# A change to a kernel

A Trainium2 kernel in raw Bass. Each change is traced through the code before it is run; then its result is given, and at the end why.

## The inputs

From the reference program:

~~~python
kernel_name = 'mk_early_fusion_d2_tok_img256_r4_ecc6dc'
~~~

The reference program's inputs, by name, type and shape:

~~~text
x: float32 [8, 1, 1024, 64]
txt: float32 [8, 32, 64]
L0_tok_d_gamma_batched: float32 [1024, 1024]
L0_tok_Wq: float32 [64, 64]
L0_tok_bq: float32 [64]
L0_tok_Wk: float32 [64, 64]
L0_tok_bk: float32 [64]
L0_tok_Wv: float32 [64, 64]
L0_tok_bv: float32 [64]
L0_tok_Wo: float32 [64, 64]
L0_tok_bo: float32 [64]
L0_tok_prelu_a: float32 []
L0_attn_qkv_w: float32 [64, 192]
L0_attn_qkv_b: float32 [192]
L0_attn_proj_w: float32 [64, 64]
L0_attn_proj_b: float32 [64]
L0_attn_rpb_table: float32 [127, 8]
L0_ffn_gate_w: float32 [64, 16]
L0_ffn_gate_b: float32 [16]
L0_ffn_w1: float32 [16, 64, 128]
L0_ffn_b1: float32 [16, 128]
L0_ffn_w2: float32 [16, 128, 64]
L0_ffn_b2: float32 [16, 64]
L0_ffn_gamma: float32 [64]
L0_ffn_beta: float32 [64]
L1_attn_Wq: float32 [64, 64]
L1_attn_Wkv: float32 [128, 64]
L1_attn_Wproj: float32 [64, 64]
L1_attn_bproj: float32 [64]
L1_ffn_ln1_w: float32 [64]
L1_ffn_ln2_w: float32 [64]
L1_ffn_wq: float32 [64, 64]
L1_ffn_wk: float32 [32, 64]
L1_ffn_wv: float32 [32, 64]
L1_ffn_wo: float32 [64, 64]
L1_ffn_router_w: float32 [8, 64]
L1_ffn_w1: float32 [8, 170, 64]
L1_ffn_w2: float32 [8, 64, 170]
L1_ffn_w3: float32 [8, 170, 64]
~~~

## The kernel

This version passes the check below. Parts that the changes do not touch are left out, as marked.

~~~python
from contextlib import ExitStack
import numpy as np
import concourse.bass as bass
from concourse import mybir
F32 = mybir.dt.float32
BF16 = mybir.dt.bfloat16
U32 = mybir.dt.uint32
ALU = mybir.AluOpType
ACT = mybir.ActivationFunctionType
AX = mybir.AxisListType
P = 128
B = 8
TX = 1024
TT = 32
N = TX + TT
C = 64
NT = 9
FULL = 8
NPAD = NT * P
BANK = 512
# ... lines 21 to 28 left out
    def sb(self, name, shape, dt=F32):
        return self.ctx.enter_context(self.nc.sbuf_tensor(f"{self.stage}_{name}", shape, dt, side=self.side))
# ... lines 31 to 92 left out
    parts = const["early"].get((no + 1, who), {})
# ... lines 94 to 116 left out
def at_least(eng, sem, value):
    if not isinstance(value, int) or value > 0:
        eng.wait_ge(sem, value)
# ... lines 120 to 133 left out
def token_mix(nc, a, const, ps, h_out):
# ... lines 135 to 138 left out
    ACC, SIDE = (4, 5), 6
    with ExitStack() as ctx:
        nm = Names(nc, ctx, const, "mix")
# ... lines 142 to 159 left out
        S = dict(zip(names, nm.sems(*names)))
# ... lines 161 to 212 left out
        def _(pe):
# ... lines 214 to 239 left out
            def y_turn(b, par):
# ... lines 241 to 259 left out
            def weigh(b, i):
# ... lines 261 to 264 left out
                pe.wait_ge(S["g_made"], n + 1)
# ... lines 266 to 315 left out
        def _(act):
# ... lines 317 to 319 left out
            def x_turned(b):
                at_least(act, S["v_mm"], b)
                act.wait_ge(S["xt_mm"], b + 1)
                act.activation(xT[:, :], ps[:, SIDE, :], ACT.Identity).then_inc(S["xt_cp"], 1)
            def projected(b, par):
                act.wait_ge(S["q_mm"], b + 1)
                at_least(act, S["s_mm"], (b - 1) * nt)
                act.activation(q[:, par, :], ps[:, SIDE, :], ACT.Identity, bias=bqk[:, 0:1]).then_inc(S["q_made"], 1)
                act.wait_ge(S["k_mm"], b + 1)
                act.activation(k[:, par, :, :], ps[:, SIDE:SIDE + 2, :], ACT.Identity, bias=bqk[:, 1:2]).then_inc(S["k_made"], 1)
            def end(b, par):
                act.wait_ge(S["pv_mm"], (b + 1) * nt)
                at_least(act, S["y_act"], b)
                act.activation(y[:, :], ps[:, ACC[par], :], ACT.Identity, bias=bo[:, 0:1]).then_inc(S["y_cp"], 1)
# ... lines 334 to 354 left out
            act.activation(wf[:, V0:V0 + C], ps[:, 4, 0:C], ACT.Identity).then_inc(S["wv_cp"], 1)
            act.activation(bv[:, :], ps[:, 4, C:2 * C], ACT.Identity).then_inc(S["wv_cp"], 1)
# ... lines 357 to 364 left out
        def _(dve):
# ... lines 366 to 373 left out
            def activate(b, par):
                dve.wait_ge(S["y_cp"], b + 1)
# ... lines 376 to 378 left out
                dve.scalar_tensor_tensor(yact[:, :], y[:, :], 0.0, neg[:, :], ALU.max, ALU.add).then_inc(S["y_act"], 1)
            def step(b, par, first, last):
                for i in range(nt):
# ... lines 382 to 384 left out
                    dve.tensor_tensor(g[:, 2 * (n % 2):2 * (n % 2) + 2, :], ps[:, 2 * (n % 2):2 * (n % 2) + 2, :],
                                      gamT[:, i, :].rearrange("p (r n) -> p r n", r=2), ALU.mult).then_inc(S["g_made"], 1)
# ... lines 387 to 410 left out
def ln_scale(dve, stats, var, rstd, sq, sems, k, n):
    var_made, root_made, rstd_made = sems
    dve.tensor_scalar(var[:, 0:n], stats[:, 0:n, 1], LN_EPS, None, ALU.add).then_inc(var_made, 1)
    dve.wait_ge(root_made, k + 1)
    dve.reciprocal(rstd[:, 0:n], sq[:, 0:n]).then_inc(rstd_made, 1)
def heads_prep(nc, a, const, ps, h_in, qt_d, kt_d, v_d, vt_d):
    H, D = 8, 8
    R = 64
    with ExitStack() as ctx:
        nm = Names(nc, ctx, const, "pre")
        h = nm.sb("h", [P, 2, NT, C])
        bst = nm.sb("bst", [P, NT, 6])
        stats = nm.sb("stats", [P, NT, 2])
# ... lines 424 to 453 left out
        def parts(x, m, slot0, n, step=1):
# ... lines 455 to 469 left out
        def measure(dve, b, par):
# ... lines 471 to 480 left out
            dve.tensor_scalar(var[:, :], stats[:, :, 1], LN_EPS, None, ALU.add).then_inc(var_made, 1)
# ... lines 482 to 620 left out
        def _(act):
            enter(act, const, "act")
            act.wait_ge(ones_set, 7)
            def copy_turned(b, chunks=range(3)):
                at_least(act, qkv_mm, b * NB)
                for c in chunks:
                    n = min(4, NT - 4 * c) * P
                    act.wait_ge(xt_mm, b * 3 + c + 1)
                    act.activation(xT[0:C, 4 * c * P:4 * c * P + n], ps[0:C, c, 0:n], ACT.Identity).then_inc(xt_cp, 1)
# ... lines 630 to 643 left out
            def copy_keys(b, par, u):
                at_least(act, k_out, (b - 1) * 16)
                act.wait_ge(qt_mm, b * 9 + 2 * u + 2)
                act.activation(kT[:, par, u, 0:TX], ps[:, (2 * u + 1) % 3, :].bitcast(BF16), ACT.Identity).then_inc(kt_cp, 1)
# ... lines 648 to 753 left out
def attend_causal(nc, a, const, ps, qt_d, kt_d, v_d, vt_d, o_d):
# ... lines 755 to 785 left out
    with ExitStack() as ctx:
        nm = Names(nc, ctx, const, stage)
# ... lines 788 to 982 left out
        def _(act):
# ... lines 984 to 993 left out
            def step(it, last):
                def out_third(u, t):
# ... lines 996 to 998 left out
                    act.activation(o[:, u % 2, t * TH:(t + 1) * TH], ps[:, 7, 0:TH], ACT.Identity).then_inc(o_cp, 1)
# ... lines 1000 to 1063 left out
def attend_heads(nc, a, const, ps, qt_d, kt_d, v_d, vt_d, o_d, corner):
# ... lines 1065 to 1086 left out
    with ExitStack() as ctx:
        nm = Names(nc, ctx, const, stage)
# ... lines 1089 to 1314 left out
        def _(act):
            enter(act, const, "act")
            def step(it, last):
                def out_third(u, t):
# ... lines 1319 to 1321 left out
                    act.activation(o[:, u % 2, t * TH:(t + 1) * TH], ps[:, 7, 0:TH], ACT.Identity).then_inc(o_cp, 1)
# ... lines 1323 to 1347 left out
        def _(dve):
# ... lines 1349 to 1352 left out
            def turned(k):
                u = k % U
                for w in range(QT):
                    bank = ps[:, 4 + side.index(("turn", 1, w)) % MRING, :].bitcast(BF16)
                    dve.wait_ge(t_mm, k * QT + w + 1)
                    if w == 0:
                        add = dve.tensor_tensor(qT[:, u, 0:TX], qT[:, u, 0:TX], bank[:, :], ALU.add)
                    else:
                        for s in range(2):
                            add = dve.tensor_tensor(qT[half(s), u, TX:N], qT[half(s), u, TX:N],
                                                    bank[half(s), s * TT:(s + 1) * TT], ALU.add)
                    add.then_inc(t_cp, 1)
# ... lines 1365 to 1400 left out
def project(nc, a, const, ps, stage, heads, D, o_d, w_in_d, bias_d, res_d, h_out, least=None):
# ... lines 1402 to 1405 left out
    with ExitStack() as ctx:
        nm = Names(nc, ctx, const, stage)
# ... lines 1408 to 1417 left out
        S = dict(zip(("w_in", "b_made", "sum_made", "ot_mm", "den_made", "rden_made", "att_made", "xt_mm", "xt_cp", "y_mm",
                      "hn_made"),
                     nm.sems("w_in", "b_made", "sum_made", "ot_mm", "den_made", "rden_made", "att_made", "xt_mm", "xt_cp",
                             "y_mm", "hn_made")))
# ... lines 1422 to 1426 left out
        PAIRS = FULL // 2
# ... lines 1428 to 1430 left out
        parts = ((0, C), (C, HR))
# ... lines 1432 to 1480 left out
        def _(pool):
            enter(pool, const, "pool")
            def add_parts(b, par):
                sums_in(pool, b)
                at_least(pool, S["ot_mm"], b - 1)
                pool.tensor_tensor(osum[:, par, :], o[:, b % OB, 0, :], o[:, b % OB, 1, :], ALU.add).then_inc(S["sum_made"], 1)
                pool.wait_ge(S["sum_made"], b + 1)
            def add_bias(b):
                x = b % RB
                rows_in(pool, b)
                pool.tensor_tensor(res[:, x, 0:FULL, :], res[:, x, 0:FULL, :], bias[:, :].unsqueeze(1)
                                   .broadcast_to([P, FULL, C]), ALU.add).then_inc(S["b_made"], 1)
                pool.wait_ge(S["b_made"], b * 2 + 1)
                pool.tensor_tensor(res[0:TT, x, FULL, :], res[0:TT, x, FULL, :], bias[0:TT, :], ALU.add)\
# ... lines 1495 to 1508 left out
        def _(pe):
# ... lines 1510 to 1521 left out
            def turn(b, par):
                at_least(pe, S["xt_cp"], b * 2)
                for m in range(PAIRS):
                    if m in (0, PAIRS - 1):
# ... lines 1526 to 1531 left out
            def back(b, par):
                at_least(pe, S["hn_made"], b * 2)
                pe.wait_ge(S["xt_cp"], b * 2 + 1)
                for m in range(PAIRS):
# ... lines 1536 to 1539 left out
                pe.matmul(ps[0:TT, Y, PAIRS * C:(PAIRS + 1) * C], xT[0:C, par, BANK:BANK + TT], w[0:C, :], start=True, stop=True)\
# ... lines 1541 to 1551 left out
        def _(act):
            enter(act, const, "act")
            load(act, 2)
            for b in range(B):
# ... lines 1556 to 1560 left out
                act.activation(xT[:, par, 0:BANK], ps[:, XT, :], ACT.Identity).then_inc(S["xt_cp"], 1)
                act.wait_ge(S["xt_mm"], b * 2 + 2)
                act.activation(xT[0:C, par, BANK:BANK + TT], ps[0:C, XT + 1, 0:TT], ACT.Identity).then_inc(S["xt_cp"], 1)
        @block.vector
        def _(dve):
# ... lines 1566 to 1587 left out
            def back(b, par):
# ... lines 1589 to 1595 left out
                dve.tensor_tensor(hn[:, par, 0:FULL, :].rearrange("p (m s) c -> p s m c", s=2),
                                  ps[:, Y:Y + 2, 0:PAIRS * C].rearrange("p s (m c) -> p s m c", c=C),
                                  res[:, b % RB, 0:FULL, :].rearrange("p (m s) c -> p s m c", s=2), ALU.add).then_inc(S["hn_made"], 1)
                dve.tensor_tensor(hn[0:TT, par, FULL, :], ps[0:TT, Y, PAIRS * C:(PAIRS + 1) * C], res[0:TT, b % RB, FULL, :], ALU.add)\
# ... lines 1600 to 1607 left out
                    early(dve, const, "dve", 0)
                if b >= B - 2:
                    early(dve, const, "dve", b - B + 3)
            back(B - 1, (B - 1) % 2)
        yield ready
MT = 6
MN = MT * P
MK = B * N // MN
EN = MN // 2
def relu_units(nc, a, const, ps, stage, h_in, h_out, gate_w, gate_b, w1_d, b1_d, w2_d, b2_d, wg_d):
# ... lines 1618 to 1628 stand in the diff
    use_no = {(n, j): i for i, (_, n, j) in enumerate(uses)}
    with ExitStack() as ctx:
        nm = Names(nc, ctx, const, stage)
        w1 = nm.sb("w1", [P, E * P])
        w0 = nm.sb("w0", [P, E * P])
        gw = nm.sb("gw", [P, 2, E])
        g0 = nm.sb("g0", [P, 2, E])
        w2 = nm.sb("w2", [P, E, C])
        iota = nm.sb("iota", [P, E])
        gb = nm.sb("gb", [P, 2, C])
        b2 = nm.sb("b2", [P, 2, C])
# ... lines 1640 to 1642 left out
        stats = nm.sb("stats", [P, MT, 2])
# ... lines 1644 to 1648 left out
        x1 = nm.sb("x1", [P, XT, EN])
        lg = nm.sb("lg", [P, MT, E])
        m8 = nm.sb("m8", [P, MT, 8])
        i8 = nm.sb("i8", [P, MT, 8], U32)
        idx = nm.sb("idx", [P, MT, 2])
        gap = nm.sb("gap", [P, MT, E])
        ex = nm.sb("ex", [P, MT, E])
        eq = nm.sb("eq", [P, 2, MT, E])
        mask = nm.sb("mask", [P, MT, E])
        top = nm.sb("top", [P, MT, E])
        tot = nm.sb("tot", [P, 2, MT])
        wt = nm.sb("wt", [P, MT, E])
        wT = nm.sb("wT", [P, 2, EN])
# ... lines 1662 to 1667 stand in the diff
        bst2 = nm.sb("bst2", [P, MT, 6])
        stats2 = nm.sb("stats2", [P, MT, 2])
        var2 = nm.sb("var2", [P, MT])
        rstd2 = nm.sb("rstd2", [P, MT])
        cen2 = nm.sb("cen2", [P, MT, C])
        ln = nm.sb("ln", [P, 3, MT, C])
        res = nm.sb("res", [P, MT, C])
# ... lines 1675 to 1681 stand in the diff
        gate_sem = nm.sems(*(f"gate_in{i}" for i in range(RING)))
        block = const["block"]
        def halves(s):
            return slice(s * C, (s + 1) * C)
        def at(step, offset):
            j, rest = divmod(step - offset, PAIRS)
            return j if rest == 0 and 0 <= j < MK else None
        def side_parts(step, parts):
            for name, part in parts:
                j = at(step, place[name])
                if j is not None:
                    part(j)
        def rows_of(d, k, s):
            return d[bass.ds(k * MN + s * EN, EN), :].rearrange("(t p) c -> p t c", p=P)
# ... lines 1696 to 1706 left out
        def stats_(dve, j):
            par = j % 2
            arrived(dve, h_sem, j, par, 2)
            for t in range(MT):
                st = dve.bn_stats(bst[:, t, :], h[:, par, t, :])
            st.then_inc(S["st_made"], 1)
        def aggregate(dve, j):
            par = j % 2
            dve.wait_ge(S["st_made"], j + 1)
            for t in range(MT):
                st = dve.bn_aggr(stats[:, t, :], bst[:, t, :])
            st.then_inc(S["agg_made"], 1)
            dve.wait_ge(S["agg_made"], j + 1)
            dve.tensor_scalar(var[:, :], stats[:, :, 1], LN_EPS, None, ALU.add).then_inc(S["var_made"], 1)
            at_least(dve, S["xn_made"], j)
            dve.tensor_tensor(cen[:, :, :], h[:, par, :, :], stats[:, :, 0:1].broadcast_to([P, MT, C]), ALU.subtract)\
                .then_inc(S["cen_made"], 1)
        def norm(dve, j):
            dve.wait_ge(S["rstd_made"], j + 1)
            dve.wait_ge(S["cen_made"], j + 1)
            if j >= 2:
                dve.wait_ge(S["side_mm"], use_no["t0", j - 2] + 1)
            dve.tensor_tensor(xm[:, j % 2, :, 1:C], cen[:, :, 1:C], rstd[:, :].unsqueeze(2).broadcast_to([P, MT, C - 1]), ALU.mult)\
                .then_inc(S["xm_made"], 1)
        def fetch(sp):
            load(sp, 0, 0)
            load(sp, 1, 1)
            for r in (0, C):
                sp.dma_start(w1[r + 1:r + C, :], w1_d[1:C, :]).then_inc(S["w_in"], 16)
                sp.dma_start(w1[r:r + 1, :], b1_d).then_inc(S["w_in"], 16)
# ... lines 1737 to 1739 left out
        def first_stats(dve):
            stats_(dve, 0)
# ... lines 1742 to 1748 left out
        def _(sp):
# ... lines 1750 to 1757 left out
            sp.dma_start(w2[:, :, :], w2_d.rearrange("(i p) c -> p i c", p=P)).then_inc(S["rows_in"], 16)
            for s in range(2):
                sp.dma_start(b2[s * E:(s + 1) * E, s, :], b2_d).then_inc(S["rows_in"], 16)
# ... lines 1761 to 1768 left out
            def gates_out(j):
                sp.wait_ge(S["side_read"], use_no["w_turn", j] + 1)
                at_least(sp, S["gx_made"], (j - 1) * PAIRS)
                sp.dma_start(wg_d[j % 2], wT[0:2 * E, j % 2, :]).then_inc(S["w_out"], 16)
            def gates_in(m):
                j, q = divmod(m, PAIRS)
                sp.wait_ge(S["w_out"], 16 * (j + 1))
                at_least(sp, S["gx_made"], m - RING + 1)
                for s in range(2):
                    src = wg_d[j % 2, s * E + 2 * q:s * E + 2 * q + 2, :].rearrange("e n -> (e n)")
                    sp.dma_start(gate[halves(s), m % RING, :, :].rearrange("p e n -> p (e n)"),
                                 src.rearrange("(o x) -> o x", o=1).broadcast_to([C, 2 * EN])).then_inc(gate_sem[m % RING], 16)
            end_rows(0)
            for step in range(FIRST, LAST):
# ... lines 1783 to 1787 left out
                j = at(step, -12 - 2 * PAIRS)
# ... lines 1789 to 1799 left out
        def _(pool):
            enter(pool, const, "pool")
            for blank in (gw[:, :, :], g0[:, :, :], b2[:, :, :], wT[:, :, :]):
# ... lines 1803 to 1814 left out
            def root(j):
# ... lines 1816 to 1820 left out
                if j >= XN:
                    pool.wait_ge(S["side_read"], use_no["y_turn", j - XN] + 1)
                pool.tensor_tensor(xn[:, j % XN, :, :], cen[:, :, :], rstd[:, :].unsqueeze(2).broadcast_to([P, MT, C]), ALU.mult)\
                    .then_inc(S["xn_made"], 1)
            def end_root(j):
                pool.wait_ge(S["var2_made"], j + 1)
                pool.tensor_tensor(rstd2[:, :], var2[:, :], half[:, :], ALU.pow).then_inc(S["rstd2_made"], 1)
            def scale(j):
# ... lines 1829 to 1832 left out
                pool.tensor_tensor(ln[:, 2, :, :], ln[:, 1, :, :], gb[:, 1, :].unsqueeze(1).broadcast_to([P, MT, C]),
                                   ALU.add).then_inc(S["beta_made"], 1)
# ... lines 1835 to 1837 left out
                pool.tensor_tensor(res[:, :, :], ln[:, 2, :, :], hb[:, :, :], ALU.add).then_inc(S["res_made"], 1)
# ... lines 1839 to 1844 left out
            for s in range(2):
                cols = slice(s * E * P // 2, (s + 1) * E * P // 2)
                pool.tensor_tensor(w1[:, cols], w1[:, cols], w0[:, cols], ALU.subtract).then_inc(S["w_made"], 1)
                pool.wait_ge(S["w_made"], s + 1)
            pool.wait_ge(S["vec_in"], 32)
            parts = (("root", lambda j: root(j) if j > 0 else None), ("end_root", end_root), ("scale", scale))
            for step in range(FIRST, LAST):
                if step == N_PAIRS - PAIRS + 3:
# ... lines 1853 to 1856 left out
        def _(pe):
            enter(pe, const, "pe")
            def side_free(name, j):
                at_least(pe, S["side_read"], use_no[name, j])
            def t0(j):
                pe.wait_ge(S["xm_made"], j + 1)
                side_free("t0", j)
                for t in range(MT // 2):
                    mm = pe.transpose(ps[:, SIDE, t * P:(t + 1) * P],
                                      xm[:, j % 2, 2 * t:2 * t + 2, :].rearrange("p s c -> p (s c)"), const["eye"][:, :])
                mm.then_inc(S["side_mm"], 1)
            def logits(j):
                side_free("logits", j)
                for t in range(MT // 2):
                    mm = pe.matmul(ps[:, SIDE, t * 2 * E:(t + 1) * 2 * E], x1[:, j % XT, t * P:(t + 1) * P],
                                   gw[:, :, :].rearrange("p s e -> p (s e)"), start=True, stop=True)
                mm.then_inc(S["side_mm"], 1)
            def w_turn(j):
                pe.wait_ge(S["wt_made"], j + 1)
                side_free("w_turn", j)
                for t in range(MT // 2):
                    mm = pe.transpose(ps[0:2 * E, SIDE, t * P:(t + 1) * P],
                                      wt[:, 2 * t:2 * t + 2, :].rearrange("p s e -> p (s e)"), const["eye"][:, :])
                mm.then_inc(S["side_mm"], 1)
            def y_turn(j):
                pe.wait_ge(S["y_cp"], j + 1)
                side_free("y_turn", j)
                for t in range(MT // 2):
                    mm = pe.transpose(ps[:, SIDE, t * P:(t + 1) * P], y[:, t * P:(t + 1) * P], const["eye"][:, :])
                mm.then_inc(S["side_mm"], 1)
            def up(m):
                pe.wait_ge(S["gx_made"], m + 1)
                for i in range(2):
# ... lines 1890 to 1898 stand in the diff
                if q == 0:
# ... lines 1900 to 1911 stand in the diff
                if step == place["t0"]:
                    pe.wait_ge(S["ones_set"], 1)
                if step == place["logits"]:
                    pe.wait_ge(S["gw_made"], 1)
                if step == -1:
                    pe.wait_ge(S["w_made"], 2)
                if step == 0:
                    pe.wait_ge(S["rows_in"], NROWS)
                if 0 <= step + 1 < N_PAIRS:
                    up(step + 1)
# ... lines 1922 to 1925 left out
        def _(act):
            enter(act, const, "act")
            def turned(j):
                act.wait_ge(S["side_mm"], use_no["t0", j] + 1)
                if j >= XT:
                    act.wait_ge(S["gx_made"], (j - XT + 1) * PAIRS)
                act.activation(x1[:, j % XT, :], ps[:, SIDE, 0:EN], ACT.Identity).then_inc(S["side_read"], 1)
            def exp(j):
                act.wait_ge(S["gap_made"], j + 1)
                at_least(act, S["wt_made"], j)
                act.activation(ex[:, :, :], gap[:, :, :], ACT.Exp).then_inc(S["exp_made"], 1)
            def w_turned(j):
                act.wait_ge(S["side_mm"], use_no["w_turn", j] + 1)
                if j == 0:
                    act.wait_ge(S["blank"], 4)
                else:
                    at_least(act, S["w_out"], 16 * (j - 1))
                    at_least(act, S["acc_mm"], (j - 1) * PAIRS)
# ... lines 1944 to 1952 stand in the diff
                    n = 2 * m + i
                    act.wait_ge(S["z_mm"], n + 1)
                    z = 2 * (n % SLOTS)
                    act.activation(g[:, m % 2, i, :, :], ps[:, z:z + 2, 0:EN], ACT.Relu).then_inc(S["g_made"], 1)
            parts = (("t0_cp", turned), ("exp", exp), ("w_turn_cp", w_turned), ("sums", sums))
            for step in range(FIRST, LAST):
                if 0 <= step + 1 < N_PAIRS:
                    hidden(step + 1)
                side_parts(step, parts)
        @block.vector
        def _(dve):
            enter(dve, const, "dve")
            not_early(dve, const, "dve")
            def top_(j):
                dve.wait_ge(S["side_mm"], use_no["logits", j] + 1)
                dve.tensor_copy(lg[:, :, :], ps[:, SIDE, 0:MT * E].rearrange("p (t e) -> p t e", e=E)).then_inc(S["side_read"], 1)
                dve.wait_ge(S["side_read"], use_no["logits", j] + 1)
# ... lines 1970 to 1987 left out
            def pick(j):
# ... lines 1989 to 1995 left out
                done(dve.tensor_tensor(mask[:, :, :], eq[:, 0, :, :], eq[:, 1, :, :], ALU.add))
                dve.wait_ge(S["exp_made"], j + 1)
                done(dve.tensor_tensor(top[:, :, :], mask[:, :, :], ex[:, :, :], ALU.mult))
            def share(j):
                done = doer(j, 5)
                done(dve.tensor_reduce(tot[:, 0, :], top[:, :, :], AX.X, ALU.add))
                done(dve.reciprocal(tot[:, 1, :], tot[:, 0, :]))
                if j > 0:
                    dve.wait_ge(S["side_mm"], use_no["w_turn", j - 1] + 1)
                dve.tensor_tensor(wt[:, :, :], top[:, :, :], tot[:, 1, :].unsqueeze(2).broadcast_to([P, MT, E]), ALU.mult)\
                    .then_inc(S["wt_made"], 1)
            def gated(m):
                j = m // PAIRS
                dve.wait_ge(gate_sem[m % RING], 32 * (m // RING + 1))
                if m % PAIRS == 0:
                    dve.wait_ge(S["side_read"], use_no["t0", j] + 1)
# ... lines 2012 to 2017 stand in the diff
                dve.tensor_tensor(y1[:, :, :], ps[:, SIDE, 0:EN].rearrange("p (t c) -> p t c", c=C), xn[:, j % XN, :, :], ALU.add)\
                    .then_inc(S["side_read"], 1)
                dve.wait_ge(S["side_read"], use_no["y_turn", j] + 1)
                for t in range(MT):
                    st = dve.bn_stats(bst2[:, t, :], y1[:, t, :])
                st.then_inc(S["end_made"], 1)
            def moments(j):
                dve.wait_ge(S["end_made"], j * 3 + 1)
                for t in range(MT):
                    st = dve.bn_aggr(stats2[:, t, :], bst2[:, t, :])
                st.then_inc(S["end_made"], 1)
                dve.wait_ge(S["end_made"], j * 3 + 2)
                dve.tensor_scalar(var2[:, :], stats2[:, :, 1], LN_EPS, None, ALU.add).then_inc(S["var2_made"], 1)
                dve.tensor_tensor(cen2[:, :, :], y1[:, :, :], stats2[:, :, 0:1].broadcast_to([P, MT, C]), ALU.subtract)\
                    .then_inc(S["end_made"], 1)
            def end_norm(j):
                dve.wait_ge(S["end_made"], (j + 1) * 3)
                dve.wait_ge(S["rstd2_made"], j + 1)
# ... lines 2036 to 2042 stand in the diff
                     ("add", add), ("moments", moments), ("end", end_norm))
            dve.wait_ge(S["iota_set"], 1)
            for step in range(FIRST, LAST):
                if 0 <= step + 2 < N_PAIRS:
                    gated(step + 2)
                side_parts(step, parts)
                if step == N_PAIRS - 2 * PAIRS:
                    early(dve, const, "dve", 0)
                if step == N_PAIRS - PAIRS + 3:
                    early(dve, const, "dve", 1)
                if step == N_PAIRS - PAIRS + 5:
                    early(dve, const, "dve", 2)
        yield ready
def expert_units(nc, a, const, ps, stage, h_in, outer, h_out, gate_w, norm_w, w1_d, w3_d, w2_d, sel_d):
    E, EP, E3 = 8, 4, 24
    UN = 3 * EP
    HID = UN * P
    MT, EN = 8, BANK
    MK = -(-B * N // (2 * EN))
    N_UNITS = MK * UN
    def en(j):
        return min(EN, (B * N - j * 2 * EN) // 2)
    def mt(j):
        return 2 * en(j) // P
    Z1, Z3, SIDE, ACC = (0, 2), 4, 6, 7
    ACT_RING, G_RING, GX = 3, 2, 4
    place = {"t0": -13, "t0_cp": -10, "logits": -10, "top": -9, "gap": -8, "exp": -6, "pick": -7, "prob": -6, "share": -5,
             "parts": -4, "w_turn": -4, "w_turn_cp": -1, "stats": -15, "sums": 14, "y_turn": 17, "add": 18}
    gate_step = [3 * (e // 2) - 3 + e % 2 for e in range(E)]
    FIRST, LAST = -16, N_UNITS + 7
    uses = sorted([(j * UN + place[n], n, j) for n in ("t0", "logits", "w_turn", "y_turn") for j in range(MK)]
                  + [(j * UN + gate_step[e], e, j) for e in range(E) for j in range(MK)], key=lambda x: x[0])
    use_no = {(n, j): i for i, (_, n, j) in enumerate(uses)}
    with ExitStack() as ctx:
        nm = Names(nc, ctx, const, stage)
        w13 = nm.sb("w13", [P, 2, HID])
        gw = nm.sb("gw", [P, 2, E])
        w2 = nm.sb("w2", [P, UN, C])
# ... lines 2081 to 2092 left out
        x1 = nm.sb("x1", [P, 2, EN])
# ... lines 2094 to 2107 left out
        wT = nm.sb("wT", [P, 2, EN], BF16)
        gx = nm.sb("gx", [P, GX, EN])
        act1 = nm.sb("act1", [P, ACT_RING, 2, EN])
        g = nm.sb("g", [P, G_RING, 2, EN])
        y = nm.sb("y", [P, EN])
# ... lines 2113 to 2116 left out
        names = ("blank", "w_in", "gate_in", "vec_in", "rows_in", "e_in", "iota_set", "half_set", "sel_made",
                 "sqr_made", "sum_made", "var_made", "rstd_made", "cen_made", "xn_made", "side_mm", "side_read",
                 "lg_made", "max_made", "gap_made", "exp_made", "share_made", "stk_made", "z1_mm", "z3_mm",
                 "act_made", "g_made", "acc_mm", "y_cp", "hx_made", "stored")
        S = dict(zip(names, nm.sems(*names)))
        h_sem = nm.sems("h_in0", "h_in1")
        block = const["block"]
        def rows_of(d, j, s):
            return d[bass.ds(j * 2 * EN + s * en(j), en(j)), :].rearrange("(t p) c -> p t c", p=P)
        def tiles_of(t, j, s):
            return t[:, 0:mt(j), :].rearrange("p (t s) c -> p s t c", s=2)[:, s, :, :]
        def halves(s):
            return slice(s * C, (s + 1) * C)
# ... lines 2130 to 2145 left out
        def load(sp, j, par):
            arrived_rows(sp, (j * 2 * EN + 2 * en(j) - 1) // N)
            for s in range(2):
                sp.dma_start(tiles_of(h[:, par, :, :], j, s), rows_of(h_in, j, s)).then_inc(h_sem[par], 16)
        def stats(dve, j):
            dve.wait_ge(S["sqr_made"], j + 1)
            at_least(dve, S["rstd_made"], j)
            dve.tensor_reduce(ssum[:, 0:mt(j)], sqr[:, 0:mt(j), :], AX.X, ALU.add).then_inc(S["sum_made"], 1)
            dve.wait_ge(S["sum_made"], j + 1)
            dve.tensor_scalar(var[:, 0:mt(j)], ssum[:, 0:mt(j)], 1.0 / C, RMS_EPS, ALU.mult, ALU.add).then_inc(S["var_made"], 1)
# ... lines 2156 to 2162 left out
        const["early"][const["building"], "dve"] = {2: lambda dve: stats(dve, 0)}
        yield fetch
        @block.sync
        def _(sp):
# ... lines 2167 to 2169 left out
            for s in range(2):
                sp.dma_start(gw[halves(s), s, :], gate_w).then_inc(S["gate_in"], 16)
                sp.dma_start(sone[s * C:s * C + E3, :], sel_d).then_inc(S["gate_in"], 16)
            sp.dma_start(w2[:, :, :], w2_d.rearrange("(i p) c -> p i c", p=P)).then_inc(S["rows_in"], 16)
# ... lines 2174 to 2178 left out
            def store(j):
                sp.wait_ge(S["side_read"], use_no["y_turn", j] + 1)
# ... lines 2181 to 2192 left out
        def _(pool):
# ... lines 2194 to 2201 left out
            def norm(j):
# ... lines 2203 to 2212 left out
                if j >= 2:
                    pool.wait_ge(S["side_mm"], use_no["t0", j - 2] + 1)
# ... lines 2215 to 2217 left out
            def rests(j):
                pool.wait_ge(S["e_in"], (j + 1) * 64)
                if j > 0:
                    pool.wait_ge(S["side_read"], use_no["y_turn", j - 1] + 1)
                pool.tensor_tensor(hx[:, 0:mt(j), :], hb[:, 0:mt(j), :], xb[:, 0:mt(j), :], ALU.add).then_inc(S["hx_made"], 1)
# ... lines 2223 to 2234 left out
        def _(pe):
            enter(pe, const, "pe")
            def side_free(name, j):
                at_least(pe, S["side_read"], use_no[name, j])
            def t0(j):
                pe.wait_ge(S["xn_made"], j + 1)
                side_free("t0", j)
                for t in range(mt(j) // 2):
                    mm = pe.transpose(ps[:, SIDE, t * P:(t + 1) * P],
                                      xn[:, j % 2, 2 * t:2 * t + 2, :].rearrange("p s c -> p (s c)"), const["eye"][:, :])
                mm.then_inc(S["side_mm"], 1)
            def logits(j):
                side_free("logits", j)
                for t in range(mt(j) // 2):
                    mm = pe.matmul(ps[:, SIDE, t * 2 * E:(t + 1) * 2 * E], x1[:, j % 2, t * P:(t + 1) * P],
                                   gw[:, :, :].rearrange("p s e -> p (s e)"), start=True, stop=True)
                mm.then_inc(S["side_mm"], 1)
            def w_turn(j):
                pe.wait_ge(S["stk_made"], j * 3 + 3)
                side_free("w_turn", j)
                for t in range(mt(j) // 2):
                    mm = pe.transpose(ps[:, SIDE, :].bitcast(BF16)[:, t * P:(t + 1) * P],
                                      stk[:, 2 * t:2 * t + 2, :].rearrange("p s e -> p (s e)"), const["eye16"][:, :])
                mm.then_inc(S["side_mm"], 1)
            def y_turn(j):
                pe.wait_ge(S["y_cp"], j + 1)
                side_free("y_turn", j)
                for t in range(mt(j) // 2):
                    mm = pe.transpose(ps[:, SIDE, t * P:(t + 1) * P], y[:, t * P:(t + 1) * P], const["eye"][:, :])
                mm.then_inc(S["side_mm"], 1)
            def gates(j, e):
                side_free(e, j)
                for s in range(2):
                    mm = pe.matmul(ps[halves(s), SIDE, 0:en(j)], sel[s * C:s * C + E3, e * C:(e + 1) * C],
                                   wT[s * C:s * C + E3, j % 2, 0:en(j)], start=True, stop=True)
                mm.then_inc(S["side_mm"], 1)
            def first(n):
                j = n // UN
                if n % UN == 0:
                    pe.wait_ge(S["side_read"], use_no["t0", j] + 1)
                at_least(pe, S["act_made"], n - 1)
                for s in range(2):
                    mm = pe.matmul(ps[:, Z1[n % 2] + s, 0:en(j)], w13[halves(s), 0, column(n):column(n) + P],
                                   x1[halves(s), j % 2, 0:en(j)], start=True, stop=True)
                mm.then_inc(S["z1_mm"], 1)
            def third(n):
                j, experts = n // UN, experts_of(n)
                at_least(pe, S["g_made"], n)
                pe.wait_ge(S["side_read"], use_no[experts[-1], j] + 1)
                m = P // len(experts)
                for i, e in enumerate(experts):
                    for s in range(2):
                        mm = pe.matmul(ps[i * m:(i + 1) * m, Z3 + s, 0:en(j)],
                                       w13[halves(s), 1, column(n) + i * m:column(n) + (i + 1) * m],
                                       gx[halves(s), e % GX, 0:en(j)], start=True, stop=True)
                mm.then_inc(S["z3_mm"], 1)
            def second(n):
                j, i = divmod(n, UN)
                pe.wait_ge(S["g_made"], n + 1)
                if i == 0:
                    at_least(pe, S["y_cp"], j)
                for s in range(2):
                    mm = pe.matmul(ps[halves(s), ACC, 0:en(j)], w2[:, column(n) // P, :], g[:, n % G_RING, s, 0:en(j)],
                                   start=i == 0, stop=i == UN - 1)
                mm.then_inc(S["acc_mm"], 1)
            parts = (("t0", t0), ("logits", logits), ("w_turn", w_turn), ("y_turn", y_turn))
# ... lines 2301 to 2320 left out
        def _(act):
            enter(act, const, "act")
            def turned(j):
                act.wait_ge(S["side_mm"], use_no["t0", j] + 1)
                if j >= 2:
                    act.wait_ge(S["z1_mm"], (j - 1) * UN)
                    act.wait_ge(S["side_read"], use_no[E - 1, j - 2] + 1)
                act.activation(x1[:, j % 2, 0:en(j)], ps[:, SIDE, 0:en(j)], ACT.Identity).then_inc(S["side_read"], 1)
# ... lines 2329 to 2333 left out
            def w_turned(j):
                act.wait_ge(S["side_mm"], use_no["w_turn", j] + 1)
                act.activation(wT[:, j % 2, 0:en(j)], ps[:, SIDE, :].bitcast(BF16)[:, 0:en(j)], ACT.Identity)\
                    .then_inc(S["side_read"], 1)
            def sums(j):
                act.wait_ge(S["acc_mm"], (j + 1) * UN)
                if j > 0:
                    act.wait_ge(S["side_mm"], use_no["y_turn", j - 1] + 1)
                act.activation(y[:, 0:en(j)], ps[:, ACC, 0:en(j)], ACT.Identity).then_inc(S["y_cp"], 1)
            parts = (("t0_cp", turned), ("exp", exp), ("w_turn_cp", w_turned), ("sums", sums))
            for n in range(FIRST, LAST):
                if 0 <= n < N_UNITS:
                    act.wait_ge(S["z1_mm"], n + 1)
                    at_least(act, S["g_made"], n - ACT_RING + 1)
# ... lines 2348 to 2352 left out
        def _(dve):
# ... lines 2354 to 2357 left out
            def top_(j):
                dve.wait_ge(S["side_mm"], use_no["logits", j] + 1)
                dve.tensor_copy(lg[:, 0:mt(j), :], ps[:, SIDE, 0:mt(j) * E].rearrange("p (t e) -> p t e", e=E))\
                    .then_inc(S["side_read"], 1)
                dve.wait_ge(S["side_read"], use_no["logits", j] + 1)
# ... lines 2363 to 2380 left out
            def pick(j):
# ... lines 2382 to 2388 left out
                done(dve.tensor_tensor(mask[:, 0:mt(j), :], eq[:, 0, 0:mt(j), :], eq[:, 1, 0:mt(j), :], ALU.add))
            def probs(j):
                done = doer(j, 4)
                made(j, "exp_made")
                done(dve.tensor_reduce(tot[:, 0, 0:mt(j)], ex[:, 0:mt(j), :], AX.X, ALU.add))
# ... lines 2394 to 2396 left out
            def share(j):
                done = doer(j, 8)
                done(dve.tensor_reduce(tot[:, 2, 0:mt(j)], top[:, 0:mt(j), :], AX.X, ALU.add))
                done(dve.tensor_scalar(tot[:, 3, 0:mt(j)], tot[:, 2, 0:mt(j)], 1e-9, None, ALU.add))
                done(dve.reciprocal(tot[:, 4, 0:mt(j)], tot[:, 3, 0:mt(j)]))
                done(dve.tensor_tensor(wt[:, 0:mt(j), :], top[:, 0:mt(j), :], tot[:, 4, 0:mt(j)].unsqueeze(2).broadcast_to([P, mt(j), E]), ALU.mult))
            def parts_(j):
                done = doer(j, 12)
                if j > 0:
                    dve.wait_ge(S["side_mm"], use_no["w_turn", j - 1] + 1)
# ... lines 2407 to 2413 left out
            def gated(j, e):
                dve.wait_ge(S["side_mm"], use_no[e, j] + 1)
                last = j * UN + 3 * (e // 2 - GX // 2) + 2
                at_least(dve, S["z3_mm"], last + 1)
                dve.tensor_tensor(gx[:, e % GX, 0:en(j)], x1[:, j % 2, 0:en(j)], ps[:, SIDE, 0:en(j)], ALU.mult).then_inc(S["side_read"], 1)
            def add(j):
                dve.wait_ge(S["side_mm"], use_no["y_turn", j] + 1)
# ... lines 2421 to 2426 left out
            for n in range(FIRST, LAST):
# ... lines 2428 to 2430 left out
                if 0 <= n < N_UNITS:
# ... lines 2432 to 2435 left out
                    dve.tensor_tensor(g[:, n % G_RING, :, 0:w], act1[:, n % ACT_RING, :, 0:w], ps[:, Z3:Z3 + 2, 0:w], ALU.mult)\
                        .then_inc(S["g_made"], 1)
# ... lines 2438 to 2443 left out
def linear_attn(nc, a, const, ps, h_in, o_d):
    H, D = 8, 8
    DV = D + 1
    with ExitStack() as ctx:
        nm = Names(nc, ctx, const, "lin")
        h = nm.sb("h", [P, 2, NT, C])
        bst = nm.sb("bst", [P, NT, 6])
        stats = nm.sb("stats", [P, NT, 2])
# ... lines 2452 to 2471 left out
        S = dict(zip(names, nm.sems(*names)))
# ... lines 2473 to 2488 left out
        def measure(dve, b, par):
# ... lines 2490 to 2499 left out
            dve.tensor_scalar(var[:, :], stats[:, :, 1], LN_EPS, None, ALU.add).then_inc(S["var_made"], 1)
# ... lines 2501 to 2590 left out
        def _(act):
# ... lines 2592 to 2599 left out
            def step(b, par, first, last):
                at_least(act, S["cx_mm"], b)
                for c, (t0, t1) in enumerate(TILES):
                    n = rows(t0)
                    act.wait_ge(S["kneg_made"], b * 3 + c + 1)
                    act.activation(va[0:n, t0:t1, 0:C],
                                   ps[0:n, 3 + c, 0:(t1 - t0) * P].rearrange("p (t c) -> p t c", c=P)[:, :, C:P],
                                   ACT.Identity).then_inc(S["va_made"], 1)
# ... lines 2608 to 2614 left out
                for j in range(3):
                    act.wait_ge(S["o_mm"], b * 3 + j + 1)
                    act.activation(o[:, j * TH:(j + 1) * TH], ps[0:H * DV, j, 0:TH], ACT.Identity).then_inc(S["o_cp"], 1)
# ... lines 2618 to 2620 left out
        def _(dve):
            enter(dve, const, "dve")
            not_early(dve, const, "dve")
            def step(b, par, first, last):
# ... lines 2625 to 2644 left out
                for j in range(3):
                    dve.wait_ge(S["qexp_made"], b * 3 + j + 1)
                    dve.scalar_tensor_tensor(qf[:, j * TH:(j + 1) * TH], ps[0:C, j, 0:TH], 0.0,
                                             qexp[:, j * TH:(j + 1) * TH], ALU.max, ALU.add).then_inc(S["qf_made"], 1)
# ... lines 2649 to 2655 left out
def causal_prep(nc, a, const, ps, h_in, u_d, qt_d, kt_d, v_d, vt_d):
    HQ, HK, D = 4, 2, 16
    HR = HQ + HK
    with ExitStack() as ctx:
        nm = Names(nc, ctx, const, "cpr")
        h = nm.sb("h", [P, 2, NT, C])
        bst = nm.sb("bst", [P, NT, 6])
        stats = nm.sb("stats", [P, NT, 2])
# ... lines 2664 to 2693 left out
        S = dict(zip(names, nm.sems(*names)))
# ... lines 2695 to 2727 left out
        def measure(dve, b, par):
# ... lines 2729 to 2738 left out
            dve.tensor_scalar(var[:, 0, :], stats[:, :, 1], LN_EPS, None, ALU.add).then_inc(S["var_made"], 1)
            dve.tensor_tensor(cen[:, :, :], h[:, par, :, :], stats[:, :, 0:1].broadcast_to([P, NT, C]), ALU.subtract)\
                .then_inc(S["cen_made"], 1)
        def norm1(dve, b, par):
# ... lines 2743 to 2752 left out
            dve.tensor_tensor(msq[:, :], rsq[:, :], stats[:, :, 1], ALU.mult).then_inc(S["msq_made"], 1)
            made(dve, b, "msq_made")
            dve.tensor_scalar(var[:, 1, :], msq[:, :], RMS_EPS, None, ALU.add).then_inc(S["var2_made"], 1)
# ... lines 2756 to 2869 left out
        def _(act):
# ... lines 2871 to 2874 left out
            def root2(b):
                act.wait_ge(S["var2_made"], b + 1)
                act.activation(sq[:, 1, :], var[:, 1, :], ACT.Sqrt).then_inc(S["root2_made"], 1)
            def values(b, c):
# ... lines 2879 to 2882 left out
                for k in range(HK):
                    act.activation(v[:, k, t0:t1, :, 0:D],
                                   got[:, :, 96 + k * D:96 + (k + 1) * D].unsqueeze(2).broadcast_to([P, t1 - t0, 2, D]),
                                   ACT.Identity).then_inc(S["v_made"], 1)
            def rows_turned(b):
                for c in range(3):
# ... lines 2889 to 2892 left out
                    act.activation(xT[:, 4 * c * P:4 * c * P + n], ps[0:C, XT + c % 2, 0:n], ACT.Identity).then_inc(S["xt_cp"], 1)
# ... lines 2894 to 2901 left out
            def step(b, par, first, last):
# ... lines 2903 to 2925 left out
                act.activation(slots(qs, 0, 3), rq[:, :, :, :].rearrange("p t h d -> p (t h) d").unsqueeze(2)
                               .broadcast_to([P, NT * HQ, 3, D]), ACT.Identity).then_inc(S["hi_made"], 1)
                act.activation(slots(ks, 1, 3, 2), rk[:, :, :, :].rearrange("p t h d -> p (t h) d").unsqueeze(2)
                               .broadcast_to([P, NT * HK, 3, D]), ACT.Identity).then_inc(S["hi_made"], 1)
# ... lines 2930 to 2951 left out
        def _(dve):
            enter(dve, const, "dve")
            def norm2(b, par):
                made(dve, b, "root2_made")
                dve.wait_ge(S["u_made"], b + 1)
                dve.reciprocal(rstd[:, 1, :], sq[:, 1, :]).then_inc(S["rstd2_made"], 1)
# ... lines 2958 to 2972 left out
            def rope(b, c):
# ... lines 2974 to 2986 left out
                for x, h0, h1 in ((rq, 0, HQ), (rk, HQ, HR)):
                    dve.tensor_tensor(x[:, t0:t1, :, :], straight[:, t0:t1, h0:h1, :], turned[:, t0:t1, h0:h1, :],
                                      ALU.add).then_inc(S["r_made"], 1)
# ... lines 2990 to 3055 left out
def _units(w):
    experts_, rows_, width = w.shape
    whole = w[:, :, :P].transpose(1, 0, 2).reshape(rows_, experts_ * P)
# ... lines 3059 to 3100 left out
        ps = ctx.enter_context(nc.psum_tensor("ps", [P, 8, BANK], F32))
# ... lines 3102 to 3177 left out
~~~

## The check

Each version is built for the chip and then run in the instruction-level simulator with its race detector on. The run must end, and the outputs must be finite and agree with the reference within bounds. A version can fail by a data race, a semaphore race, a deadlock, NaN or inf, wrong values, a read of memory that it has not written, or a refusal by the build. The simulator fills memory that was never written with NaN and refuses most reads of bytes that still belong to an earlier tile.

## Change 1, to the kernel above

~~~diff
--- before.py
+++ after.py
@@ -1618,11 +1618,11 @@
     E = 16
     PAIRS = E // 2
     N_PAIRS = MK * PAIRS
-    SLOTS, SIDE, ACC = 3, 6, 7
+    SLOTS, SIDE, ACC = 2, 6, (4, 5)
     XN, XT, RING, AHEAD = 4, 3, 6, 4
     place = {"stats": -14, "aggregate": -13, "root": -13, "norm": -12, "t0": -11, "t0_cp": -11, "logits": -10, "top": -10,
              "gap": -9, "exp": -9, "pick": -8, "share": -8, "w_turn": -7, "w_turn_cp": -6, "w_out": -6,
-             "sums": 7, "y_turn": 10, "add": 10, "moments": 11, "end_root": 11, "end": 12, "scale": 12}
+             "sums": 7, "whole": 7, "y_turn": 10, "add": 10, "moments": 11, "end_root": 11, "end": 12, "scale": 12}
     FIRST, LAST = -14, N_PAIRS + 5
     uses = sorted([(j * PAIRS + place[n], n, j) for n in ("t0", "logits", "w_turn", "y_turn") for j in range(MK)],
                   key=lambda x: x[0])
@@ -1662,6 +1662,7 @@
         gate = nm.sb("gate", [P, RING, 2, EN])
         gx = nm.sb("gx", [P, 2, 2, EN])
         g = nm.sb("g", [P, 2, 2, 2, EN])
+        y0 = nm.sb("y0", [P, EN])
         y = nm.sb("y", [P, EN])
         hb = nm.sb("hb", [P, MT, C])
         y1 = nm.sb("y1", [P, MT, C])
@@ -1675,7 +1676,7 @@
         names = ("blank", "w_in", "w_made", "gate_in", "gw_made", "vec_in", "rows_in", "e_in", "iota_set", "half_set",
                  "ones_set", "st_made", "agg_made", "var_made", "rstd_made", "cen_made",
                  "xn_made", "xm_made", "side_mm", "side_read", "lg_made", "max_made", "gap_made", "exp_made", "share_made", "wt_made", "w_out",
-                 "gx_made", "z_mm", "g_made", "acc_mm", "y_cp", "end_made", "var2_made", "rstd2_made",
+                 "gx_made", "z_mm", "g_made", "acc_mm", "y0_cp", "y_cp", "end_made", "var2_made", "rstd2_made",
                  "ln_made", "gamma_made", "beta_made", "res_made", "stored")
         S = dict(zip(names, nm.sems(*names)))
         h_sem = nm.sems("h_in0", "h_in1")
@@ -1890,9 +1891,9 @@
                     n = 2 * m + i
                     at_least(pe, S["g_made"], n - SLOTS + 1)
                     e = n % E
-                    for s in range(2):
-                        mm = pe.matmul(ps[:, 2 * (n % SLOTS) + s, 0:EN], w1[halves(s), e * P:(e + 1) * P], gx[halves(s), m % 2, i, :],
-                                       start=True, stop=True)
+                    for s, c in ((0, 0), (1, 1), (0, 1), (1, 0)):
+                        mm = pe.matmul(ps[halves(c), 2 * (n % SLOTS) + s, 0:EN], w1[halves(s), e * P + c * C:e * P + (c + 1) * C],
+                                       gx[halves(s), m % 2, i, :], start=True, stop=True)
                     mm.then_inc(S["z_mm"], 1)
             def down(m):
                 j, q = divmod(m, PAIRS)
@@ -1900,12 +1901,12 @@
                     at_least(pe, S["y_cp"], j)
                     pe.wait_ge(S["side_read"], use_no["w_turn", j] + 1)
                     for s in range(2):
-                        pe.matmul(ps[halves(s), ACC, 0:EN], b2[:, s, :], wT[:, j % 2, :], start=True, stop=False)
+                        pe.matmul(ps[halves(s), ACC[0], 0:EN], b2[0:C, s, :], wT[0:C, j % 2, :], start=True, stop=False)
                 for i in range(2):
                     pe.wait_ge(S["g_made"], 2 * m + i + 1)
-                    for s in range(2):
-                        mm = pe.matmul(ps[halves(s), ACC, 0:EN], w2[:, 2 * q + i, :], g[:, m % 2, i, s, :], start=False,
-                                       stop=q == PAIRS - 1 and i == 1)
+                    for r, s in ((0, 0), (1, 1), (0, 1), (1, 0)):
+                        mm = pe.matmul(ps[halves(s), ACC[r], 0:EN], w2[halves(r), 2 * q + i, :], g[halves(r), m % 2, i, s, :],
+                                       start=r == 1 and q == 0 and i == 0, stop=q == PAIRS - 1 and i == 1)
                 mm.then_inc(S["acc_mm"], 1)
             parts = (("t0", t0), ("logits", logits), ("w_turn", w_turn), ("y_turn", y_turn))
             for step in range(FIRST, LAST):
@@ -1944,9 +1945,8 @@
                 act.activation(wT[0:2 * E, j % 2, :], ps[0:2 * E, SIDE, 0:EN], ACT.Identity).then_inc(S["side_read"], 1)
             def sums(j):
                 act.wait_ge(S["acc_mm"], (j + 1) * PAIRS)
-                if j > 0:
-                    act.wait_ge(S["side_mm"], use_no["y_turn", j - 1] + 1)
-                act.activation(y[:, :], ps[:, ACC, 0:EN], ACT.Identity).then_inc(S["y_cp"], 1)
+                at_least(act, S["y_cp"], j)
+                act.activation(y0[:, :], ps[:, ACC[0], 0:EN], ACT.Identity).then_inc(S["y0_cp"], 1)
             def hidden(m):
                 at_least(act, S["acc_mm"], m - 1)
                 for i in range(2):
@@ -2012,6 +2012,12 @@
                 at_least(dve, S["z_mm"], 2 * (m - 2) + 2)
                 dve.tensor_tensor(gx[:, m % 2, :, :], x1[:, j % XT, :].unsqueeze(1).broadcast_to([P, 2, EN]),
                                   gate[:, m % RING, :, :], ALU.mult).then_inc(S["gx_made"], 1)
+            def whole(j):
+                dve.wait_ge(S["acc_mm"], (j + 1) * PAIRS)
+                dve.wait_ge(S["y0_cp"], j + 1)
+                if j > 0:
+                    dve.wait_ge(S["side_mm"], use_no["y_turn", j - 1] + 1)
+                dve.tensor_tensor(y[:, :], ps[:, ACC[1], 0:EN], y0[:, :], ALU.add).then_inc(S["y_cp"], 1)
             def add(j):
                 dve.wait_ge(S["side_mm"], use_no["y_turn", j] + 1)
                 dve.wait_ge(S["xn_made"], j + 1)
@@ -2036,7 +2042,7 @@
                 at_least(dve, S["gamma_made"], j)
                 dve.tensor_tensor(ln[:, 0, :, :], cen2[:, :, :], rstd2[:, :].unsqueeze(2).broadcast_to([P, MT, C]), ALU.mult)\
                     .then_inc(S["ln_made"], 1)
-            parts = (("stats", lambda j: stats_(dve, j) if j > 0 else None),
+            parts = (("whole", whole), ("stats", lambda j: stats_(dve, j) if j > 0 else None),
                      ("aggregate", lambda j: aggregate(dve, j) if j > 0 else None),
                      ("norm", lambda j: norm(dve, j) if j > 0 else None),
                      ("top", top_), ("gap", gap_), ("pick", pick), ("share", share),
~~~

### Trace

1. The hunks, in order.
- Constants: `SLOTS` goes from 3 to 2, `ACC` becomes the pair (4, 5), and `place` gains `"whole": 7`. This touches PSUM banks 0-5 and 7.
- A new SBUF buffer `y0` [128, EN] is added, 1536 bytes per partition.
- A new semaphore `y0_cp` is added.
- `up`: four K=64, M=64 matmuls per expert replace two with M=128.
- `down`: the bias contracts over `0:C`, and the contraction of each expert is split by `r` over banks 4 and 5.
- `sums` (ACT): copies bank 4 to `y0` and increments `y0_cp`. The wait on `side_mm` is removed and a wait on `y_cp` is added.
- `whole` (DVE): adds bank 5 and `y0` into `y` and increments `y_cp`.
- DVE `parts`: `whole` becomes the first entry.

2. Sizes. MT = 6, so MN = 768, EN = 384 and MK = 8·1056/768 = 11. PAIRS = 8 and N_PAIRS = 88. An output of 384 fp32 is 1536 bytes and fits a 2 KiB bank. Slots use banks 2·(n % 2) + s, which are 0-3. ACC takes 4 and 5, and SIDE takes 6. Nothing overlaps within the stage. `y0` adds 1.5 KiB, and the total cannot be formed from the printed lines.

3. `up`: do different row tiles write one bank? The order (s,c) is (0,0), (1,1), (0,1), (1,0). The bank is z+s and the row tile is s, so bank z+0 takes only rows 0-63 and bank z+1 only rows 64-127. The PSUM page of the Trainium skill warns of row tiles sharing a bank and quadrant, and here none do. Each weight slice `e * P + c * C` has 64 columns, and its output lands at partitions c·64. Together they give the same 128 hidden rows as before. The increment sits on the last matmul, and the TensorE page of the Trainium skill says matmuls start and end in program order.

4. Slot reuse with two slots. For n = 2, `at_least(pe, S["g_made"], n - SLOTS + 1)` needs 1, so the ReLU of n = 0 has read banks 0-1. For n = 17 it needs 16, which covers n = 15, the previous user of banks 2-3. The arithmetic is right.

5. `down`: are the accumulation flags right? In bank 4 the bias matmuls carry `start=True` on partitions 0-63 and 64-127, which are different quadrants. All r = 0 matmuls then add, from row tile 0, as does the bias with `b2[0:C, s, :]`. In bank 5 the r = 1 matmuls start at q = 0, i = 0, once per half `s`, and add after that. Non-zero bias rows are 0-31 (`s * E:(s + 1) * E`), so the cut to 64 rows loses nothing. Bank 4 plus bank 5 is the full contraction, and the values are right.

6. Reuse of banks 4 and 5. `down` at q = 0 waits `y_cp >= j`. `y_cp` now comes from `whole`, which has itself waited `y0_cp >= j`. Both reads are therefore over before the restart. `whole` has one PSUM input and one SBUF input, both from partition 0, and writes SBUF, which is legal for DVE. `y0` is written before its read by `dve.wait_ge(S["y0_cp"], j + 1)`, and it is rewritten only after `at_least(act, S["y_cp"], j)`. The removed `side_mm` wait for `y` moved to `whole` intact.

7. The new cross-engine dependency: `sums(j)` on ACT must run before `whole(j)` on DVE can finish. Can either queue be blocked on the other at that point? Both parts sit at offset 7, so for j = 0 both fall in step 7. What else falls in step 7 is found from `divmod(step - offset, PAIRS)`.
- ACT: `t0_cp` gives 7+11 = 18, remainder 2, so none. `exp` gives 7+9 = 16, which is j = 2 with remainder 0. `w_turn_cp` gives 13, so none. `sums` gives 0, which is j = 0.
- DVE: `whole` gives j = 0. `gap` gives 16, which is j = 2. `top` gives 17, `pick` and `share` 15, `stats` 21, `aggregate` 20 and `norm` 19, so none of those run.

8. Program order in step 7.
- ACT runs `hidden(8)`, then the tuple `(("t0_cp", turned), ("exp", exp), ("w_turn_cp", w_turned), ("sums", sums))`, so it runs `exp(2)` and then `sums(0)`.
- `exp(2)` begins with `act.wait_ge(S["gap_made"], j + 1)`, which asks for 3.
- DVE runs `gated(9)`, then `parts` with `("whole", whole)` first, so it runs `whole(0)` and only later `gap_(2)`.
- `whole(0)` waits `acc_mm >= 8` and then `y0_cp >= 1`.

9. Where is the third `gap_made` increment? The body of `gap_` is in lines 1970 to 1987, left out. The name, the `gap` tile that `exp` reads, and the place of `gap` at -9 (equal to that of `exp`, one after `top`) put it in `gap_`. Only `top_(2)` at step 6 could otherwise supply it, and the separate semaphore `max_made` fits the work of `top_`.

10. The cycle, then. DVE stands at `wait_ge(S["y0_cp"], 1)` in `whole(0)`. The only increment of `y0_cp` is in `sums(0)`, behind `exp(2)` on ACT. ACT stands at `wait_ge(S["gap_made"], 3)`, whose increment is in `gap_(2)`, behind `whole(0)` on DVE. Each queue runs its own waits in order, so neither can move on.

11. Does the passing version have the same ring? There `sums(0)` increments `y_cp` and no DVE part waits on `y_cp`. DVE reaches `gap_(2)` freely, `exp(2)` follows, then `sums(0)`. The ring comes from the new wait together with the head position of `whole` in the tuple.

12. Could j = 2 be skipped in some way? `at` returns j while 0 <= j < 11, and neither `exp` nor `gap` carries a guard on j in the tuples. Every stage instance meets step 7, since FIRST is -14 and LAST is 93. The block does not depend on timing.

13. Does something fail before step 7? Steps -14 to 6 use `up`, `hidden` and `down` for pairs up to 7. The slots and flags of those closed in steps 3 to 5. The first `whole` and the first `sums` are both in step 7. `acc_mm` reaches 8 without `y_cp`, since `down(0)` asks only for 0.

14. Weighing. Banks, flags, row tiles and the handover of `y` all close. The ordering of `exp(2)` before `sums(0)` on ACT against `whole(0)` before `gap_(2)` on DVE forms a cycle that holds on every schedule. The one unseen link is the `gap_made` increment inside `gap_`, which the names and places support strongly. The forecast is a deadlock at step 7 of the relu stage, with ACT on `gap_made` and DVE on `y0_cp`.

Verdict before the run: it deadlocks (chance of passing: 6 in 100).

### Result

The version deadlocked.

~~~text
DeadlockException: Deadlock detected!
simulate(): machine quiescent with 13 timeline(s) still parked — deadlock:
  Core 0: ACT waits for DVE, DVE waits for ACT.
  Core 0: ACT is stuck at I-24988 (EventSemaphore, just before kernel.py:1937): mo0_gap_made (Sem240) is 2 and must be >= 3. DVE I-25663 (TensorTensor, kernel.py:1975) would add 1, but comes 1 instruction after I-25661, where DVE is stuck; 8 more instructions would add to it.
  Core 0: DVE is stuck at I-25661 (TensorTensor, kernel.py:2020): mo0_y0_cp (Sem249) is 0 and must be >= 1. ACT I-24991 (Activation, kernel.py:1949) would add 1, but comes 2 instructions after I-24988, where ACT is stuck; 10 more instructions would add to it.
  Core 0: SP is st
~~~

## Trying a fix

Steps 7 to 10 of the trace found this ring. ACT's `exp(2)` is the stop at `mo0_gap_made` 2 of 3, and DVE's `whole(0)` is the stop at `mo0_y0_cp` 0 of 1. The repair must put `gap_` ahead of `whole` in DVE's queue.

~~~diff
--- before.py
+++ after.py
@@ -2043,9 +2043,9 @@
                 dve.tensor_tensor(ln[:, 0, :, :], cen2[:, :, :], rstd2[:, :].unsqueeze(2).broadcast_to([P, MT, C]), ALU.mult)\
                     .then_inc(S["ln_made"], 1)
-            parts = (("whole", whole), ("stats", lambda j: stats_(dve, j) if j > 0 else None),
+            parts = (("stats", lambda j: stats_(dve, j) if j > 0 else None),
                      ("aggregate", lambda j: aggregate(dve, j) if j > 0 else None),
                      ("norm", lambda j: norm(dve, j) if j > 0 else None),
                      ("top", top_), ("gap", gap_), ("pick", pick), ("share", share),
-                     ("add", add), ("moments", moments), ("end", end_norm))
+                     ("whole", whole), ("add", add), ("moments", moments), ("end", end_norm))
             dve.wait_ge(S["iota_set"], 1)
             for step in range(FIRST, LAST):
~~~

In step 7 DVE now issues `gap_(2)` before `whole(0)`, so `exp(2)` and then `sums(0)` can run and raise `y0_cp`. `sums(0)` also needs `acc_mm` 8, whose inputs come from earlier steps. The same order recurs every eight steps. `down(8)` asks for `y_cp` 1 only in the next step. No count or space changes. The remaining risk is a race or a flag fault that the deadlock hid, or a wait in a left-out line. Chance of passing: 87 in 100.

The patched version passed the check.

The run confirms that the new order of DVE's `parts` ends the deadlock and that the rest of the change passes in the simulator; the patched version was not run on a chip. The patch cures the fault and keeps the whole change, but `whole` can no longer start before `gap_` in their shared step. "The repair must put `gap_` ahead of `whole`" is false: `sums` ahead of `exp` in ACT's `parts` would also break the ring. That `down(8)` comes in the next step is a guess at PE's left-out loop.

## Why change 1 failed

A queue stopped at a wait cannot supply an increment placed after it. The rule comes from the code's order and the message. In the starting kernel `sums` incremented `y_cp` directly, and no printed DVE part at that step waited on ACT's sum, so `gap_` could run. The hang page of the Trainium skill names unsatisfiable semaphore waits as a cause of hangs, so a chip would likely hang too (not run).

The trace in hindsight. The forecast was right, with the right cause. Steps 7 to 10 decided it.

Step 10 is false in "The only increment of `y0_cp` is in `sums(0)`": one line increments it, but `sums` runs for 11 values of j. The message counts one pending and 10 more, and `sums(0)` is the first.

Step 9 rested on left-out lines for the `gap_made` increment. The message bears it out: a DVE TensorTensor right behind the parked one would add it. The counts agree, 2 + 1 + 8 = 11. The pass of the patched version supports the bank and flag steps in simulation only.

To carry over. When a new cross-engine wait is added to staged parts, list for each step which parts of both engines fall in it, with their different unit indices, and check that the new part does not stand ahead, in the same step or in a later one, of a part whose result the other engine needs before it can supply the wait.
